# A change to a kernel

A Trainium2 kernel in Tile for eight cores. Each change is traced through the code before it is run; then its result is given, and at the end why.

## The inputs

From the reference program:

~~~python
kernel_name = 'mk_conv_preact_d2_conv_nchw64_r2_425499'
~~~

The reference program's inputs, by name, type and shape, before any split over the cores:

~~~text
x: bfloat16 [16, 32, 128, 128]
L0_conv_att_w1: bfloat16 [17, 32]
L0_conv_bn_gamma: bfloat16 [17]
L0_conv_bn_beta: bfloat16 [17]
L0_conv_att_w2: bfloat16 [4, 17]
L0_conv_weight: bfloat16 [4, 32, 1, 3, 3]
L0_conv_conv1_w: bfloat16 [32, 32]
L0_conv_conv1_b: bfloat16 [32]
L1_conv_w_hidden: bfloat16 [192, 32]
L1_conv_w_dw: bfloat16 [192, 1, 3, 3]
L1_conv_norm_w: bfloat16 [64]
L1_conv_norm_b: bfloat16 [64]
L1_conv_w_out: bfloat16 [32, 64]
~~~

## The kernel

This version passes the check below.

~~~python
import numpy as np
import ml_dtypes
import concourse.bass as bass
import concourse.tile as tile
from concourse import mybir
from concourse.libnrt import (
    PhysicalAddress,
    get_dma_mask_from_physical,
    logical_to_physical_core_id,
)
F32 = mybir.dt.float32
BF16 = mybir.dt.bfloat16
AF = mybir.ActivationFunctionType
ALU = mybir.AluOpType
AX = mybir.AxisListType
GN_EPS = 1e-5
LN_EPS = 1e-5
BN_EPS = 1e-5
def input_shard_spec():
    return {"x": (("core_a", "core_b", "hbm"), None, None, None)}
def _dft_tables():
    py, px = np.meshgrid(np.arange(8), np.arange(8), indexing="ij")
    aq, ak, ci = [], [], []
    done = set()
    for ky in range(8):
        for kx in range(8):
            if (ky, kx) in done:
                continue
            done.add((ky, kx))
            done.add(((-ky) % 8, (-kx) % 8))
            th = 2 * np.pi * (ky * py + kx * px) / 8
            re, im = np.cos(th).ravel(), -np.sin(th).ravel()
            if ky % 4 == 0 and kx % 4 == 0:
                aq.append(re)
                ak.append(re)
                ci.append(re / 64)
                continue
            aq += [re, im, re, im]
            ak += [re, im, im, re]
            ci += [2 * re / 64, -2 * re / 64, 2 * im / 64, 2 * im / 64]
    pad = 128 - len(aq)
    z = [np.zeros(64)] * pad
    return np.array(aq + z), np.array(ak + z), np.array(ci + z)
def _constants():
    aq, ak, ci = _dft_tables()
    fq = np.concatenate([aq.T, aq.T], 0)
    fk = np.concatenate([ak.T, ak.T], 0)
    blk = np.kron(np.eye(2), np.ones((64, 64)))
    cent = np.eye(128) - blk / 64
    ones = np.kron(np.eye(2), np.ones((64, 32))) / 64
    bf = np.concatenate([fq, fk, ci, cent, ones, np.eye(128)], 1)
    sel = np.kron(np.ones((4, 4)), np.eye(32)) / 4
    f32 = np.concatenate([sel, np.eye(128)], 1)
    return bf.astype(ml_dtypes.bfloat16), f32.astype(np.float32)
def kernel(tc, ins, outs):
    nc = tc.nc
    out = outs[0]
    x = ins["x"]
    cbf_np, cf_np = _constants()
    cbf_d = nc.inline_tensor(cbf_np, name="dft_consts")
    cf_d = nc.inline_tensor(cf_np, name="sel_consts")
    import contextlib
    import itertools
    with contextlib.ExitStack() as es:
        E = es.enter_context
        const = E(tc.tile_pool(name="const", bufs=1))
        big = E(tc.tile_pool(name="big", bufs=2))
        mid = E(tc.tile_pool(name="mid", bufs=2))
        work = E(tc.tile_pool(name="work", bufs=3))
        small = E(tc.tile_pool(name="small", bufs=2))
        psum = E(tc.tile_pool(name="ps", bufs=1, space=bass.MemoryType.PSUM))
        dram = E(tc.tile_pool(name="dram", bufs=1, space=bass.MemoryType.DRAM))
        turn = [0]
        def ps(bank=None):
            if bank is None:
                bank = turn[0]
                turn[0] = (bank + 1) % 8
            return psum.tile([128, 512], F32, name=f"ps{bank}", tag=f"ps{bank}")
        gath = dram.tile([16, 32, 128, 128], BF16, name="gath")
        x4 = [mid.tile([128, 4, 10, 128], BF16, name="x4", tag="x4") for _ in range(2)]
        cbf = const.tile([128, cbf_np.shape[1]], BF16, name="cbf")
        cf = const.tile([128, 256], F32, name="cf")
        XS, XR, XW = 32 * 128 * 128, 128, 128
        xa = x[:, :, :, :]
        def load_x4(b):
            t = x4[b]
            def rows(s, g, n, r, k):
                off = xa.offset + b * XS + (s * 32 + g * 8 - 1 + r) * XR
                return bass.AP(xa.tensor, off, [[8 * XR, n], [128 * XR, 32], [1, k * XW]])
            for s in (1, 2):
                nc.sync.dma_start(t[:, s].rearrange("p r w -> p (r w)"), rows(s, 0, 4, 0, 10))
            nc.sync.dma_start(t[32:128, 0].rearrange("p r w -> p (r w)"), rows(0, 1, 3, 0, 10))
            nc.sync.dma_start(t[0:32, 0, 1:10].rearrange("p r w -> p (r w)"), rows(0, 0, 1, 1, 9))
            nc.sync.dma_start(t[0:96, 3].rearrange("p r w -> p (r w)"), rows(3, 0, 3, 0, 10))
            nc.sync.dma_start(t[96:128, 3, 0:9].rearrange("p r w -> p (r w)"), rows(3, 3, 1, 0, 9))
        eps = const.tile([128, 1], F32, name="eps")
        nc.vector.memset(eps[:], GN_EPS)
        for t in x4:
            nc.vector.memset(t[0:32, 0, 0, :], 0.0)
            nc.vector.memset(t[96:128, 3, 9, :], 0.0)
        load_x4(0)
        aw1_b = const.tile([32, 17], BF16, name="aw1_b")
        nc.scalar.dma_start(cf[:], cf_d[:, :])
        nc.scalar.dma_start(aw1_b[:], ins["L0_conv_att_w1"].rearrange("h c -> c h"))
        nc.scalar.preload_act_table_set("natural_log_exp_and_others")
        wk_b = const.tile([32, 37], BF16, name="wk_b")
        c1_b = const.tile([32, 32], BF16, name="c1_b")
        aw2_b = const.tile([17, 6], BF16, name="aw2_b")
        def col(name):
            return ins[name].rearrange("(h a) -> h a", a=1)
        nc.gpsimd.dma_start(c1_b[:], ins["L0_conv_conv1_w"][:, :])
        nc.gpsimd.dma_start(
            wk_b[:, 0:36].rearrange("c (k t) -> c k t", k=4),
            ins["L0_conv_weight"].rearrange("k c a i j -> c k (a i j)"),
        )
        nc.gpsimd.dma_start(wk_b[:, 36:37], col("L0_conv_conv1_b"))
        nc.gpsimd.dma_start(aw2_b[:, 0:4], ins["L0_conv_att_w2"].rearrange("k h -> h k"))
        nc.gpsimd.dma_start(aw2_b[:, 4:5], col("L0_conv_bn_gamma"))
        nc.gpsimd.dma_start(aw2_b[:, 5:6], col("L0_conv_bn_beta"))
        load_x4(1)
        nc.sync.dma_start(cbf[:], cbf_d[:, :])
        wh = const.tile([96, 2, 32], BF16, name="wh")
        wd = const.tile([96, 2, 9], BF16, name="wd")
        wo_b = const.tile([32, 64], BF16, name="wo_b")
        nwb_b = const.tile([64, 2], BF16, name="nwb_b")
        nc.gpsimd.dma_start(wh[:], ins["L1_conv_w_hidden"].rearrange("(h o) c -> o h c", h=2))
        nc.gpsimd.dma_start(
            wd[:], ins["L1_conv_w_dw"].rearrange("(h o) a i j -> o h (a i j)", h=2)
        )
        nc.gpsimd.dma_start(wo_b[:], ins["L1_conv_w_out"][:, :])
        nc.gpsimd.dma_start(nwb_b[:, 0:1], col("L1_conv_norm_w"))
        nc.gpsimd.dma_start(nwb_b[:, 1:2], col("L1_conv_norm_b"))
        fq, fk = cbf[:, 0:128], cbf[:, 128:256]
        ci = cbf[:, 256:320]
        cent = cbf[:, 320:448]
        ones = cbf[:, 448:512]
        identb = cbf[:, 512:640]
        sel, ident = cf[:, 0:128], cf[:, 128:256]
        def f32_of(t, name):
            f = const.tile(list(t.shape), F32, name=name)
            nc.scalar.copy(f[:], t[:])
            return f
        def l0_params():
            c1r = const.tile([32, 4, 32], F32, name="c1r")
            nc.scalar.copy(c1r[:], c1_b[:].unsqueeze(1).to_broadcast([32, 4, 32]))
            p = ps(4)
            nc.tensor.matmul(
                p[:, 0:32], c1r[:].rearrange("o g c -> o (g c)"), ident[0:32, 0:32], start=True, stop=True
            )
            c1T = const.tile([128, 32], F32, name="c1T")
            nc.scalar.copy(c1T[:], p[:, 0:32])
            wkf = f32_of(wk_b, "wkf")
            p = ps(5)
            nc.tensor.matmul(p[:, 0:37], sel[0:32, :], wkf[:], start=True, stop=True)
            wk = const.tile([128, 37], F32, name="wk")
            nc.scalar.activation(wk[:], p[:, 0:37], AF.Copy, scale=4.0)
            aw1 = f32_of(aw1_b, "aw1")
            aw2 = const.tile([17, 6], F32, name="aw2")
            nc.scalar.activation(aw2[:, 0:4], aw2_b[:, 0:4], AF.Copy, scale=1.0 / 30.0)
            nc.scalar.activation(aw2[:, 4:5], aw2_b[:, 4:5], AF.Copy, scale=float(1.0 / np.sqrt(1.0 + BN_EPS)))
            nc.scalar.copy(aw2[:, 5:6], aw2_b[:, 5:6])
            return c1T, wk, aw1, aw2
        def l1_params():
            whs = const.tile([96, 2, 9, 32], BF16, name="whs")
            for h in range(2):
                nc.gpsimd.tensor_tensor(
                    whs[:, h],
                    wh[:, h, :].unsqueeze(1).to_broadcast([96, 9, 32]),
                    wd[:, h, :].unsqueeze(2).to_broadcast([96, 9, 32]),
                    op=ALU.mult,
                )
            w1 = const.tile([96, 3, 192], BF16, name="w1")
            for h in range(2):
                p = ps(4 + h)
                for dy in range(3):
                    nc.tensor.matmul(
                        p[0:96, dy * 96 : dy * 96 + 96],
                        whs[:, h, dy * 3 : dy * 3 + 3, :].rearrange("o j c -> o (j c)"),
                        identb[0:96, 0:96],
                        start=True,
                        stop=True,
                    )
                nc.scalar.copy(
                    w1[:, :, h * 96 : h * 96 + 96],
                    p[0:96, 0:288].rearrange("p (d o) -> p d o", d=3),
                )
            p = ps(6)
            for h in range(2):
                O = slice(h * 64, h * 64 + 64)
                nc.tensor.matmul(p[O, 0:32], wo_b[:], identb[0:32, 0:32], start=True, stop=True,
                                 tile_position=(0, h * 64), skip_group_check=True)
                nc.tensor.matmul(p[O, 32:34], identb[0:64, 0:64], nwb_b[:], start=True, stop=True,
                                 tile_position=(0, h * 64), skip_group_check=True)
            nwr = const.tile([128, 34], F32, name="nwr")
            nc.scalar.copy(nwr[:], p[:, 0:34])
            wn = const.tile([128, 64], BF16, name="wn")
            wb = const.tile([128, 64], BF16, name="wb")
            for i, t in enumerate((wn, wb)):
                nc.gpsimd.memset(t[:], 0.0)
                for h in range(2):
                    P = slice(h * 64, h * 64 + 64)
                    nc.scalar.activation(
                        t[P, h * 32 : h * 32 + 32], nwr[P, 0:32], AF.Copy, scale=nwr[P, 32 + i : 33 + i]
                    )
            return w1, wn, wb
        def gn_scalars(stats, tag, bias=None, bank=None):
            mv = small.tile([128, 2], F32, name="mv", tag=tag + "mv")
            nc.vector.bn_aggr(mv[:], stats[:])
            if bias is not None:
                nc.vector.tensor_tensor(mv[:, 0:1], mv[:, 0:1], bias, op=ALU.add)
            nc.vector.scalar_tensor_tensor(
                mv[:, 1:2], mv[:, 0:1], mv[:, 0:1], mv[:, 1:2], op0=ALU.mult, op1=ALU.add
            )
            p = ps(bank)
            nc.tensor.matmul(p[:, 0:2], sel, mv[:], start=True, stop=True)
            yield
            me = small.tile([128, 2], F32, name="me", tag=tag + "me")
            nc.vector.tensor_copy(me[:], p[:, 0:2])
            var = small.tile([128, 2], F32, name="var", tag=tag + "var")
            nc.vector.scalar_tensor_tensor(
                var[:, 0:1], me[:, 0:1], me[:, 0:1], me[:, 1:2], op0=ALU.mult, op1=ALU.subtract
            )
            r = small.tile([128, 2], F32, name="rn", tag=tag + "rn")
            nc.scalar.activation(var[:, 1:2], var[:, 0:1], AF.Ln, scale=-1.0, bias=eps[:])
            nc.scalar.activation(r[:, 0:1], var[:, 1:2], AF.Exp, scale=-0.5)
            yield
            nc.vector.scalar_tensor_tensor(
                r[:, 1:2], me[:, 0:1], -1.0, r[:, 0:1], op0=ALU.mult, op1=ALU.mult
            )
            return me, r
        def l0_stats(b):
            st = small.tile([128, 8, 6], F32, name="st0", tag="st0")
            def chunk(i):
                s, g = (1, 2, 0, 3)[i // 2], i % 2
                nc.vector.bn_stats(
                    st[:, i, :],
                    x4[b][:, s, 1 + 4 * g : 5 + 4 * g, :].rearrange("p r w -> p (r w)"),
                )
            return st, chunk
        def l0_xn():
            xn = mid.tile([128, 4, 10, 130], BF16, name="xn", tag="xn", bufs=2)
            nc.gpsimd.memset(xn[:, :, :, 0:1], 0.0)
            nc.gpsimd.memset(xn[:, :, :, 129:130], 0.0)
            return xn
        def l0_norm(b, xn, r, s, eng):
            eng.tensor_scalar(
                xn[:, s, :, 1:129], x4[b][:, s], r[:, 0:1], r[:, 1:2], op0=ALU.mult, op1=ALU.add
            )
            if s == 0:
                eng.memset(xn[0:32, 0, 0, :], 0.0)
            elif s == 3:
                eng.memset(xn[96:128, 3, 9, :], 0.0)
        def l0_weights(me, r, bank):
            pooled = small.tile([128, 1], F32, name="pooled", tag="pooled")
            nc.vector.scalar_tensor_tensor(
                pooled[:], me[:, 0:1], r[:, 0:1], r[:, 1:2], op0=ALU.mult, op1=ALU.add
            )
            p = ps(bank)
            nc.tensor.matmul(
                p[0:17, 0:128], aw1[:], pooled[0:32, :].to_broadcast([32, 128]), start=True, stop=True
            )
            ab = small.tile([17, 128], F32, name="att_ab", tag="att_ab")
            nc.scalar.activation(ab[:], p[0:17, 0:128], AF.Relu, scale=aw2[:, 4:5], bias=aw2[:, 5:6])
            sg = small.tile([128, 2], F32, name="sg", tag="sg")
            nc.scalar.activation(sg[:, 0:1], pooled[:], AF.Exp, scale=-1.0)
            yield
            p = ps(bank + 1)
            nc.tensor.matmul(p[:, 0:4], ab[:], aw2[:, 0:4], start=True, stop=True)
            yield
            mx = small.tile([128, 1], F32, name="att_mx", tag="att_mx")
            nc.vector.reduce_max(mx[:], p[:, 0:4], axis=AX.X, negate=True)
            ex = small.tile([128, 4], F32, name="att_ex", tag="att_ex")
            nc.scalar.activation(ex[:], p[:, 0:4], AF.Exp, bias=mx[:], accum_out=sg[:, 1:2])
            yield
            tap = small.tile([128, 9, 4], F32, name="tap", tag="tap")
            nc.vector.tensor_tensor(
                tap[:],
                wk[:, 0:36].rearrange("p (k t) -> p t k", k=4),
                ex[:].unsqueeze(1).to_broadcast([128, 9, 4]),
                op=ALU.mult,
            )
            nc.vector.scalar_tensor_tensor(
                sg[:, 0:1], sg[:, 0:1], 1.0, sg[:, 1:2], op0=ALU.add, op1=ALU.mult
            )
            agg = small.tile([128, 9], F32, name="agg", tag="agg")
            nc.vector.reduce_sum(agg[:], tap[:], axis=AX.X)
            nc.vector.reciprocal(sg[:, 0:1], sg[:, 0:1])
            w0 = small.tile([128, 9, 32], BF16, name="w0", tag="w0")
            nc.vector.scalar_tensor_tensor(
                w0[:],
                c1T[:].unsqueeze(1).to_broadcast([128, 9, 32]),
                sg[:, 0:1],
                agg[:].unsqueeze(2).to_broadcast([128, 9, 32]),
                op0=ALU.mult,
                op1=ALU.mult,
            )
            return w0
        def l0_conv(b, xn, half, pt):
            r0 = half * 4
            for t in (9, 0, 1, 2, 3, 4, 5, 6, 7, 8):
                ky, kx = divmod(t, 3)
                for g in range(4):
                    P = slice(g * 32, g * 32 + 32)
                    for s in range(4):
                        if t == 9:
                            w, src = identb[P, g * 32 : g * 32 + 32], x4[b][P, s, r0 + 1 : r0 + 5, :]
                        else:
                            w, src = w0s[b][P, t, :], xn[P, s, r0 + ky : r0 + ky + 4, kx : kx + 128]
                        nc.tensor.matmul(
                            pt[g][s * 32 : s * 32 + 32, :],
                            w,
                            src,
                            start=(t == 9),
                            stop=(t == 8),
                            tile_position=(g * 32, s * 32),
                        )
                yield
        def l0_out(half, pt, y4, g):
            r0 = g * 8 + half * 4
            nc.scalar.activation(
                y4[:, r0 : r0 + 4, 1:129],
                pt[g][:].rearrange("p (r w) -> p r w", r=4),
                AF.Identity,
                bias=wk[:, 36:37],
            )
        def new_y4():
            y4 = mid.tile([128, 32, 130], BF16, name="y4", tag="y4")
            nc.gpsimd.memset(y4[:, :, 0:1], 0.0)
            nc.gpsimd.memset(y4[:, :, 129:130], 0.0)
            return y4, small.tile([128, 8, 6], F32, name="st1", tag="st1")
        def new_y3():
            y3 = big.tile([96, 16, 130, 8], BF16, name="y3", tag="y3")
            nc.gpsimd.memset(y3[:, :, 0, :], 0.0)
            nc.gpsimd.memset(y3[:, :, 129, :], 0.0)
            return y3
        def l0_yn(y4, r, yn, d, q, n, eng):
            dst = yn[d][:, q * 4 : (q + n) * 4].rearrange("p k r x -> p r k x")
            c0 = d + q * 32
            src = y4[:, :, c0 : c0 + 32 * n].rearrange("p r (k x) -> p r k x", x=8)
            eng.tensor_scalar(dst, src, r[:, 0:1], r[:, 1:2], op0=ALU.mult, op1=ALU.add)
            if d == 0 and q == 0:
                eng.memset(yn[0][:, 0, :, 0:1], 0.0)
            elif d == 2 and q + n == 4:
                eng.memset(yn[2][:, 15, :, 7:8], 0.0)
        def l0_gather(yn, y3, d, q, n, eng):
            K = slice(q * 4, (q + n) * 4)
            for s in range(4):
                eng.dma_start(
                    y3[d * 32 : d * 32 + 32, K, 1 + s * 32 : 33 + s * 32, :],
                    yn[d][s * 32 : s * 32 + 32, K],
                )
        def new_yn():
            return [mid.tile([128, 16, 32, 8], BF16, name="yn", tag=f"yn{d}", bufs=1) for d in range(3)]
        bank = dict(q0=0, q1=1, k0=2, k1=3, inv=4, qk0=5, qk1=0, oc=1, v=6, fin=4, dp=7)
        def next_banks():
            b = dict(bank)
            bank.update(q0=b["qk0"], q1=b["qk1"], inv=b["oc"], qk0=b["v"], qk1=b["qk0"], oc=b["qk1"],
                        v=b["fin"], fin=b["oc"])
        class Step:
            def __init__(self, y3, y4, z, band, cg, half=None):
                self.y3, self.y4, self.z, self.band, self.cg, self.half = y3, y4, z, band, cg, half
                self.qk = work.tile([128, 8, 128], BF16, name="qk", tag="qk", bufs=3)
            def where(self, jj, h):
                if self.half is None:
                    return (2 * jj + h) * 32 + self.band * 8, self.cg * 4
                return (2 * self.half + h) * 32 + self.band * 8, self.cg * 8 + jj * 4
            def conv_qk(self, jj):
                p = ps(bank["qk0" if jj == 0 else "qk1"])
                for k in range(2):
                    for h in range(2):
                        r0, c0 = self.where(jj, h)
                        q = k * 2 + h
                        for dy in range(3):
                            for a in range(2):
                                nc.tensor.matmul(
                                    p[a * 64 : a * 64 + 64, q * 128 : q * 128 + 128],
                                    self.y3[:, c0 + k * 2 + a, r0 + dy : r0 + dy + 8, :].rearrange(
                                        "p r x -> p (r x)"
                                    ),
                                    w1[:, dy, 0:128],
                                    start=(dy == 0),
                                    stop=(dy == 2),
                                    tile_position=(0, a * 64),
                                    skip_group_check=True,
                                )
                nc.scalar.copy(
                    self.qk[:, jj * 4 : jj * 4 + 4, :], p[:].rearrange("p (q c) -> p q c", q=4)
                )
            def conv_v(self):
                p = ps(bank["v"])
                for dy in range(3):
                    for jj in range(2):
                        for h in range(2):
                            r0, c0 = self.where(jj, h)
                            src = self.y3[:, c0 : c0 + 4, r0 + dy : r0 + dy + 8, :]
                            nc.tensor.matmul(
                                p[h * 64 : h * 64 + 64, jj * 256 : jj * 256 + 256],
                                w1[:, dy, 128:192],
                                src.rearrange("p k r x -> p k (r x)"),
                                start=(dy == 0 and jj == 0),
                                stop=(dy == 2),
                                tile_position=(0, h * 64),
                                skip_group_check=True,
                            )
                self.v = work.tile([128, 512], BF16, name="v", tag="v", bufs=5)
                nc.scalar.copy(self.v[:], p[:])
            def dft(self):
                qp = [ps(bank["q0"]), ps(bank["q1"])]
                self.kp = [ps(bank["k0"]), ps(bank["k1"])]
                for i, (pp, f) in enumerate(((qp, fq), (self.kp, fk))):
                    for a in range(2):
                        P = slice(a * 64, a * 64 + 64)
                        nc.tensor.matmul(
                            pp[a][:].rearrange("p (q c) -> p q c", q=8),
                            f[P, :],
                            self.qk[P, :, i * 64 : i * 64 + 64],
                            start=True,
                            stop=True,
                            tile_position=(a * 64, 0),
                        )
                self.qh = work.tile([128, 2, 512], BF16, name="qh", tag="qh", bufs=2)
                for a in range(2):
                    nc.scalar.copy(self.qh[:, a, :], qp[a][:])
                self.prod = work.tile([128, 2, 512], BF16, name="prod", tag="prod", bufs=3)
            def products(self, a):
                nc.vector.tensor_tensor(
                    self.prod[:, a, :], self.kp[a][:], self.qh[:, a, :], op=ALU.mult
                )
            def inverse(self, eng=None):
                p = ps(bank["inv"])
                for jk in range(4):
                    for a in range(2):
                        c0 = jk * 128 + a * 64
                        for h in range(2):
                            h0 = jk * 128 + h * 64
                            nc.tensor.matmul(
                                p[h * 64 : h * 64 + 64, c0 : c0 + 64],
                                self.prod[:, a, h0 : h0 + 64],
                                ci,
                                start=True,
                                stop=True,
                                tile_position=(0, h * 64),
                                skip_group_check=True,
                            )
                self.ob = work.tile([128, 512], BF16, name="ob", tag="ob", bufs=3)
                if eng is None:
                    nc.vector.tensor_copy(self.ob[:], p[:])
                else:
                    eng.copy(self.ob[:], p[:])
            def center_halves(self, banks):
                oc = [ps(b) for b in banks]
                C = [slice(0, 256), slice(256, 512)]
                for i in range(2):
                    for h in range(2):
                        H = slice(h * 64, h * 64 + 64)
                        nc.tensor.matmul(oc[i][H, 0:256], cent[:, H], self.ob[:, C[i]], start=True, stop=True,
                                         tile_position=(0, h * 64), skip_group_check=True)
                for i in range(2):
                    nc.scalar.activation(self.sq[:, C[i]], oc[i][:, 0:256], AF.Square)
                for i in range(2):
                    nc.vector.tensor_tensor(self.g[:, C[i]], oc[i][:, 0:256], self.v[:, C[i]], op=ALU.mult)
            def center(self, split=None):
                self.sq = work.tile([128, 512], BF16, name="sq", tag="sq", bufs=3)
                self.g = work.tile([128, 512], BF16, name="g", tag="g", bufs=3)
                if split:
                    self.center_halves(split)
                    return
                oc = ps(bank["oc"])
                for h in range(2):
                    H = slice(h * 64, h * 64 + 64)
                    nc.tensor.matmul(oc[H], cent[:, H], self.ob[:], start=True, stop=True,
                                     tile_position=(0, h * 64), skip_group_check=True)
                nc.scalar.activation(self.sq[:], oc[:], AF.Square)
                nc.vector.tensor_tensor(self.g[:], oc[:], self.v[:], op=ALU.mult)
            def project(self):
                self.project_sums()
                self.rstd()
            def project_sums(self):
                self.fin = ps(bank["fin"])
                self.dp = ps(bank["dp"])
                for dst, w, src in (
                    (self.dp[:, 0:256], wb[:], self.v),
                    (self.dp[:, 256:512], ones, self.sq),
                    (self.fin[:, 0:256], wn[:], self.g),
                ):
                    for jj in range(2):
                        O = slice(jj * 64, jj * 64 + 64)
                        nc.tensor.matmul(
                            dst[O], w, src[:, jj * 256 : jj * 256 + 256],
                            start=True, stop=True, tile_position=(0, jj * 64), skip_group_check=True,
                        )
            def half_mms(self, dst, *terms):
                O = slice(self.cg * 64, self.cg * 64 + 64)
                for m, (w, src) in enumerate(terms):
                    d = dst[O] if len(src.shape) == 2 else dst[O].rearrange("p (k r x) -> p k r x", k=8, r=8)
                    nc.tensor.matmul(d, w, src, start=m == 0, stop=m == len(terms) - 1,
                                     tile_position=(0, O.start), skip_group_check=True)
            def half_gated(self, dst):
                self.half_mms(dst, (wn[:], self.g[:]))
            def half_squares(self, dst):
                self.half_mms(dst, (ones, self.sq[:]))
            def half_rest(self, dst):
                b0, c0, P = self.band * 8, 1 + self.cg * 64, slice(self.half * 64, self.half * 64 + 64)
                res = self.y4[:, b0 : b0 + 8, c0 : c0 + 64].rearrange("p r (k x) -> p k r x", x=8)
                self.half_mms(dst, (wb[:], self.v[:]), (identb[:, P], res))
            def half_z(self, t, rest):
                i, c0 = self.cg * 64, self.cg * 64
                P = slice(self.half * 64, self.half * 64 + 64)
                nc.vector.tensor_tensor(
                    self.z[P, :, c0 : c0 + 64].rearrange("p r (k x) -> p k r x", x=8),
                    t[i : i + 64].rearrange("p (k r x) -> p k r x", k=8, r=8),
                    rest[i : i + 64].rearrange("p (k r x) -> p k r x", k=8, r=8),
                    op=ALU.add,
                )
            def rstd(self):
                rs = work.tile([128, 256], F32, name="rs", tag="rs", bufs=3)
                nc.scalar.activation(rs[:], self.dp[:, 256:512], AF.Ln, bias=eps[:])
                nc.scalar.activation(rs[:], rs[:], AF.Exp, scale=-0.5)
                self.rs = rs
            def finish(self):
                t = work.tile([128, 256], F32, name="t", tag="t", bufs=3)
                nc.vector.tensor_tensor(t[:], self.fin[:, 0:256], self.rs[:], op=ALU.mult)
                nc.vector.tensor_tensor(t[:], t[:], self.dp[:, 0:256], op=ALU.add)
                b0, c0 = self.band * 8, self.cg * 32
                nc.gpsimd.tensor_tensor(
                    self.z[:, :, c0 : c0 + 32].rearrange("p r (k x) -> p k r x", k=4),
                    t[:].rearrange("p (k r x) -> p k r x", k=4, r=8),
                    self.y4[:, b0 : b0 + 8, 1 + c0 : 33 + c0].rearrange("p r (k x) -> p k r x", k=4),
                    op=ALU.add,
                )
        pieces = [(b, band, slice(0, 4)) for b in range(2) for band in range(4)]
        pieces[-1:] = [(1, 3, slice(0, 2)), (1, 3, slice(2, 4))]
        groups = [(2,), (4, 6), (1, 3), (5, 7)]
        few = [(i, j) for i in range(len(pieces) - 3, len(pieces)) for j in range(len(groups))]
        def rows_of(t, piece):
            return t.rearrange("o (s d r) w -> d s o (r w)", s=4, d=4)[piece[1], piece[2]]
        def send(cc, i, z):
            b, band, strips = piece = pieces[i]
            zf = z[:].rearrange("p r w -> p (r w)")
            for arm in tc.SwitchCoreId([mybir.EngineType.Pool, mybir.EngineType.SP]):
                rank = arm.logical % 8
                node0 = arm.logical - rank
                phys = [
                    logical_to_physical_core_id(node0 + r, arm.node_id_4, trn_type="TRN2")
                    for r in range(8)
                ]
                masks = [0] + [get_dma_mask_from_physical(phys[r], phys[0]) for r in range(1, 8)]
                by_group = (i, 0) in few
                if rank == 0:
                    if i == 0:
                        cc.wait_entry_barrier(synchronizes=[gath[:]])
                    queues = itertools.cycle([nc.sync, nc.gpsimd] if by_group else [nc.sync])
                    for k, dst in zip(range(strips.start, strips.stop), rows_of(out[b], piece)):
                        next(queues).dma_start(dst, zf[k * 32 : k * 32 + 32])
                    for j, ranks in enumerate(groups if by_group else [range(1, 8)]):
                        sem = cc.sems[len(pieces) - 3 + few.index((i, j)) if by_group else i]
                        n = sum(masks[r].bit_count() for r in ranks)
                        cc.wait_inc(sem, n, acquire=[rows_of(gath[2 * r + b], piece) for r in ranks])
                        for r in ranks:
                            next(queues).dma_start(
                                rows_of(out[2 * r + b], piece), rows_of(gath[2 * r + b], piece)
                            )
                else:
                    pa = PhysicalAddress.from_phys(phys[0], node_id=arm.node_id_4)
                    j = [rank in ranks for ranks in groups].index(True)
                    cc.remote_dma(
                        rows_of(gath[2 * rank + b], piece),
                        zf[strips.start * 32 : strips.stop * 32],
                        remote_sem=cc.sems[len(pieces) - 3 + few.index((i, j)) if by_group else i],
                        pid=pa.pnc,
                        routing_id=pa.rid,
                        dma_engine_mask=masks[rank],
                    )
        ET = mybir.EngineType
        with tc.manual_schedule(engines={ET.PE, ET.Activation, ET.DVE, ET.SP}):
            def run(gen, fill=lambda: None):
                try:
                    while True:
                        next(gen)
                        fill()
                except StopIteration as e:
                    return e.value
            def take(gen, n):
                for _ in range(n):
                    next(gen)
            ys = [new_y4(), new_y4()]
            y3s = [new_y3(), new_y3()]
            xns = [l0_xn(), l0_xn()]
            c1T, wk, aw1, aw2 = l0_params()
            st0, chunk0 = l0_stats(0)
            st1, chunk1 = l0_stats(1)
            for i in range(8):
                chunk0(i)
            todo = [lambda i=i: chunk1(i) for i in range(8)]
            def fill():
                if todo:
                    todo.pop(0)()
            w0s = {}
            def l0_half(b, half, bank, order):
                p = [ps(bank + g) for g in range(4)]
                conv = l0_conv(b, xns[b], half, p)
                next(conv)
                yield
                run(conv)
                for g, k in zip(range(4), order):
                    yield
                    l0_out(half, p, ys[b][0], g)
                    nc.vector.bn_stats(ys[b][1][:, half * 4 + k, :], p[k][:])
            gn = gn_scalars(st0, "g0", bank=6)
            next(gn)
            fill()
            next(gn)
            fill()
            me, r = run(gn)
            att = l0_weights(me, r, 4)
            next(att)
            l0_norm(0, xns[0], r, 3, nc.gpsimd)
            l0_norm(0, xns[0], r, 0, nc.vector)
            l0_norm(0, xns[0], r, 2, nc.vector)
            next(att)
            half0 = l0_half(0, 0, 0, (1, 0, 3, 2))
            next(half0)
            l0_norm(0, xns[0], r, 1, nc.vector)
            next(att)
            fill()
            w0s[0] = run(att)
            half1 = l0_half(0, 1, 4, (1, 0, 3, 2))
            next(half0)
            take(half1, 2)
            while todo:
                fill()
            gn = gn_scalars(st1, "g0", bank=0)
            next(gn)
            run(half0)
            next(gn)
            take(half1, 2)
            me, r1 = run(gn)
            att = l0_weights(me, r1, 1)
            for s in range(3):
                l0_norm(1, xns[1], r1, s, nc.gpsimd)
            run(half1)
            next(att)
            gn1 = gn_scalars(ys[0][1], "g1", bias=wk[:, 36:37], bank=3)
            next(gn1)
            l0_norm(1, xns[1], r1, 3, nc.vector)
            next(att)
            next(gn1)
            next(att)
            w1, wn, wb = l1_params()
            _, r = run(gn1)
            y4 = ys[0][0]
            yn = new_yn()
            l0_yn(y4, r, yn, 0, 0, 2, nc.vector)
            l0_gather(yn, y3s[0], 0, 0, 2, nc.sync)
            l0_yn(y4, r, yn, 1, 0, 2, nc.vector)
            l0_gather(yn, y3s[0], 1, 0, 2, nc.gpsimd)
            w0s[1] = run(att)
            half0 = l0_half(1, 0, 4, (1, 0, 3, 2))
            half1 = l0_half(1, 1, 0, (1, 0, 3, 2))
            take(half0, 2)
            take(half1, 2)
            l0_yn(y4, r, yn, 2, 0, 2, nc.vector)
            l0_gather(yn, y3s[0], 2, 0, 2, nc.sync)
            for d in range(3):
                l0_yn(y4, r, yn, d, 2, 2, nc.vector)
                l0_gather(yn, y3s[0], d, 2, 2, nc.gpsimd if d == 1 else nc.sync)
            run(half0)
            run(half1)
            y4, sty = ys[1]
            with tc.collective(
                replica_groups=[list(range(8))], shared_outs=[gath[:]], sems=len(pieces) - 3 + len(few)
            ) as cc:
                plan, zs = [], []
                for i, (b, band, strips) in enumerate(pieces):
                    zs.append(None)
                    if strips.stop - strips.start == 4:
                        plan += [(i, b, band, cg, None, cg == 3) for cg in range(4)]
                    else:
                        plan += [(i, b, band, cg, strips.start // 2, cg == 1) for cg in range(2)]
                steps = {}
                N = len(plan)
                def retire(n):
                    steps.pop(n).finish()
                    i, *_, done = plan[n]
                    if done:
                        send(cc, i, zs[i])
                for n in range(N):
                    i, b, band, cg, half, _ = plan[n]
                    if cg == 0:
                        zs[i] = zs[i - 1] if half == 1 else work.tile([128, 8, 128], BF16, name="z", tag="z", bufs=3)
                    new = steps[n] = Step(y3s[b], ys[b][0], zs[i], band, cg, half)
                    prev, old, last, done = (steps.get(n - k) for k in (1, 2, 3, 4))
                    if prev:
                        prev.dft()
                    if old:
                        old.inverse()
                    if done:
                        retire(n - 4)
                    if prev:
                        prev.products(0)
                        prev.products(1)
                    new.conv_qk(0)
                    new.conv_qk(1)
                    if n == N - 1:
                        break
                    if old:
                        old.center()
                    new.conv_v()
                    if last:
                        last.project()
                    next_banks()
                    if n == 0:
                        gn1 = gn_scalars(sty, "g1", bias=wk[:, 36:37], bank=bank["dp"])
                        next(gn1)
                        yn = new_yn()
                    if n == 1:
                        next(gn1)
                    if n == 2:
                        _, r = run(gn1)
                    if 2 <= n <= 13:
                        q, d = divmod(n - 2, 3)
                        l0_yn(y4, r, yn, d, q, 1, nc.vector)
                        if q % 2 == 1:
                            l0_gather(yn, y3s[1], d, q - 1, 2, nc.sync)
                free = [bank[k] for k in ("inv", "dp", "q1", "k0", "k1", "qk0", "q0")]
                def use(*names):
                    for k in names:
                        bank[k] = free.pop(0)
                    return [bank[k] for k in names]
                def pair_rs(e2):
                    rs = work.tile([128, 512], F32, name="rsh", tag="rsh", bufs=2)
                    nc.scalar.activation(rs[:], e2[:], AF.Ln, bias=eps[:])
                    nc.scalar.activation(rs[:], rs[:], AF.Exp, scale=-0.5)
                    return rs
                def pair_t(a, rs):
                    t = work.tile([128, 512], F32, name="th", tag="th", bufs=2)
                    nc.vector.tensor_tensor(t[:], a[:], rs[:], op=ALU.mult)
                    return t
                s0, s1, s2, s3 = (steps[N - 4 + k] for k in range(4))
                oc1 = use("oc")
                s1.center()
                (ba,), (be,) = use("fin"), use("dp")
                a, e2 = ps(ba), ps(be)
                s0.half_squares(e2)
                s0.half_gated(a)
                qs, ks = use("q0", "q1"), use("k0", "k1")
                s3.dft()
                s1.half_squares(e2)
                rs = pair_rs(e2)
                s3.products(0)
                s3.products(1)
                free += qs[0:1]
                inv2 = use("inv")
                s2.inverse()
                s1.half_gated(a)
                s3.conv_v()
                vb = [bank["v"]]
                rest = ps(oc1[0])
                s0.half_rest(rest)
                s1.half_rest(rest)
                t = pair_t(a, rs)
                s0.half_z(t, rest)
                free += qs[1:2]
                inv3 = use("inv")
                s3.inverse(nc.scalar)
                free += inv2
                oc2 = use("oc")
                s2.center()
                s3.center(ks)
                s1.half_z(t, rest)
                send(cc, len(pieces) - 2, s1.z)
                rest = ps(be)
                s2.half_rest(rest)
                s3.half_rest(rest)
                e2 = ps(inv3[0])
                s2.half_squares(e2)
                s3.half_squares(e2)
                rs = pair_rs(e2)
                a = ps(vb[0])
                s2.half_gated(a)
                s3.half_gated(a)
                t = pair_t(a, rs)
                s2.half_z(t, rest)
                s3.half_z(t, rest)
                send(cc, len(pieces) - 1, s3.z)
~~~

## The check

Each version is built for the chip and then run in the instruction-level simulator with its race detector on. The run must end, and the outputs must be finite and agree with the reference within bounds. A version can fail by a data race, a semaphore race, a deadlock, NaN or inf, wrong values, a read of memory that it has not written, or a refusal by the build. The simulator fills memory that was never written with NaN and refuses most reads of bytes that still belong to an earlier tile. Tile gives a tile its slot at its first write; tiles of one tag take their slots in the order in which the code first writes them, while other ready work may be reordered; a deadlock over slots is found when the kernel is built.

## Change 1, to the kernel above

~~~diff
--- before.py
+++ after.py
@@ -171,7 +171,7 @@
                 )
             w1 = const.tile([96, 3, 192], BF16, name="w1")
             for h in range(2):
-                p = ps(4 + h)
+                p = ps(6 + h)
                 for dy in range(3):
                     nc.tensor.matmul(
                         p[0:96, dy * 96 : dy * 96 + 96],
@@ -184,7 +184,7 @@
                     w1[:, :, h * 96 : h * 96 + 96],
                     p[0:96, 0:288].rearrange("p (d o) -> p d o", d=3),
                 )
-            p = ps(6)
+            p = ps(4)
             for h in range(2):
                 O = slice(h * 64, h * 64 + 64)
                 nc.tensor.matmul(p[O, 0:32], wo_b[:], identb[0:32, 0:32], start=True, stop=True,
@@ -242,13 +242,13 @@
             nc.gpsimd.memset(xn[:, :, :, 0:1], 0.0)
             nc.gpsimd.memset(xn[:, :, :, 129:130], 0.0)
             return xn
-        def l0_norm(b, xn, r, s, eng):
+        def l0_norm(b, xn, r, s, eng, lo=0, hi=10):
             eng.tensor_scalar(
-                xn[:, s, :, 1:129], x4[b][:, s], r[:, 0:1], r[:, 1:2], op0=ALU.mult, op1=ALU.add
-            )
-            if s == 0:
+                xn[:, s, lo:hi, 1:129], x4[b][:, s, lo:hi], r[:, 0:1], r[:, 1:2], op0=ALU.mult, op1=ALU.add
+            )
+            if s == 0 and lo == 0:
                 eng.memset(xn[0:32, 0, 0, :], 0.0)
-            elif s == 3:
+            elif s == 3 and hi == 10:
                 eng.memset(xn[96:128, 3, 9, :], 0.0)
         def l0_weights(me, r, bank):
             pooled = small.tile([128, 1], F32, name="pooled", tag="pooled")
@@ -598,14 +598,12 @@
             w0s = {}
             def l0_half(b, half, bank, order):
                 p = [ps(bank + g) for g in range(4)]
-                conv = l0_conv(b, xns[b], half, p)
-                next(conv)
-                yield
-                run(conv)
+                yield from l0_conv(b, xns[b], half, p)
                 for g, k in zip(range(4), order):
+                    l0_out(half, p, ys[b][0], g)
+                    if b == 0:
+                        nc.vector.bn_stats(ys[b][1][:, half * 4 + k, :], p[k][:])
                     yield
-                    l0_out(half, p, ys[b][0], g)
-                    nc.vector.bn_stats(ys[b][1][:, half * 4 + k, :], p[k][:])
             gn = gn_scalars(st0, "g0", bank=6)
             next(gn)
             fill()
@@ -623,44 +621,48 @@
             l0_norm(0, xns[0], r, 1, nc.vector)
             next(att)
             fill()
+            w1, wn, wb = l1_params()
             w0s[0] = run(att)
-            half1 = l0_half(0, 1, 4, (1, 0, 3, 2))
-            next(half0)
-            take(half1, 2)
             while todo:
                 fill()
-            gn = gn_scalars(st1, "g0", bank=0)
+            take(half0, 8)
+            gn = gn_scalars(st1, "g0", bank=4)
             next(gn)
-            run(half0)
+            take(half0, 1)
             next(gn)
+            half1 = l0_half(0, 1, 4, (1, 0, 3, 2))
+            take(half1, 4)
+            take(half0, 2)
+            me, r1 = run(gn)
+            att = l0_weights(me, r1, 0)
+            take(half0, 2)
+            next(att)
+            take(half1, 5)
+            next(att)
+            take(half1, 1)
+            for s in range(4):
+                l0_norm(1, xns[1], r1, s, nc.gpsimd, 0, 6)
+            for s in range(4):
+                l0_norm(1, xns[1], r1, s, nc.gpsimd, 6, 10)
+            next(att)
             take(half1, 2)
-            me, r1 = run(gn)
-            att = l0_weights(me, r1, 1)
-            for s in range(3):
-                l0_norm(1, xns[1], r1, s, nc.gpsimd)
+            w0s[1] = run(att)
             run(half1)
-            next(att)
-            gn1 = gn_scalars(ys[0][1], "g1", bias=wk[:, 36:37], bank=3)
+            half0 = l0_half(1, 0, 0, (1, 0, 3, 2))
+            take(half0, 2)
+            gn1 = gn_scalars(ys[0][1], "g1", bias=wk[:, 36:37], bank=7)
             next(gn1)
-            l0_norm(1, xns[1], r1, 3, nc.vector)
-            next(att)
+            take(half0, 8)
             next(gn1)
-            next(att)
-            w1, wn, wb = l1_params()
             _, r = run(gn1)
             y4 = ys[0][0]
             yn = new_yn()
-            l0_yn(y4, r, yn, 0, 0, 2, nc.vector)
-            l0_gather(yn, y3s[0], 0, 0, 2, nc.sync)
-            l0_yn(y4, r, yn, 1, 0, 2, nc.vector)
-            l0_gather(yn, y3s[0], 1, 0, 2, nc.gpsimd)
-            w0s[1] = run(att)
-            half0 = l0_half(1, 0, 4, (1, 0, 3, 2))
-            half1 = l0_half(1, 1, 0, (1, 0, 3, 2))
-            take(half0, 2)
-            take(half1, 2)
-            l0_yn(y4, r, yn, 2, 0, 2, nc.vector)
-            l0_gather(yn, y3s[0], 2, 0, 2, nc.sync)
+            for q in range(2):
+                for d in range(3):
+                    l0_yn(y4, r, yn, d, q, 1, nc.vector)
+                    l0_gather(yn, y3s[0], d, q, 1, nc.gpsimd if d == 1 else nc.sync)
+            half1 = l0_half(1, 1, 4, (1, 0, 3, 2))
+            take(half1, 10)
             for d in range(3):
                 l0_yn(y4, r, yn, d, 2, 2, nc.vector)
                 l0_gather(yn, y3s[0], d, 2, 2, nc.gpsimd if d == 1 else nc.sync)
@@ -709,19 +711,22 @@
                     if last:
                         last.project()
                     next_banks()
-                    if n == 0:
-                        gn1 = gn_scalars(sty, "g1", bias=wk[:, 36:37], bank=bank["dp"])
+                    if n < 4:
+                        for k in (2 * n, 2 * n + 1):
+                            nc.vector.bn_stats(sty[:, k, :], y4[:, 4 * k : 4 * k + 4, 1:129])
+                    if n == 3:
+                        gn1 = gn_scalars(sty, "g1", bank=bank["dp"])
                         next(gn1)
                         yn = new_yn()
-                    if n == 1:
+                    if n == 4:
                         next(gn1)
-                    if n == 2:
+                    if n == 5:
                         _, r = run(gn1)
-                    if 2 <= n <= 13:
-                        q, d = divmod(n - 2, 3)
-                        l0_yn(y4, r, yn, d, q, 1, nc.vector)
-                        if q % 2 == 1:
-                            l0_gather(yn, y3s[1], d, q - 1, 2, nc.sync)
+                    if 6 <= n <= 11:
+                        for q, d in (divmod(2 * n - 12, 3), divmod(2 * n - 11, 3)):
+                            l0_yn(y4, r, yn, d, q, 1, nc.vector)
+                            if q % 2 == 1:
+                                l0_gather(yn, y3s[1], d, q - 1, 2, nc.sync)
                 free = [bank[k] for k in ("inv", "dp", "q1", "k0", "k1", "qk0", "q0")]
                 def use(*names):
                     for k in names:
~~~

### Trace

**Step 1. Hunks in diff order.**
- `l1_params`: the `w1` products move from banks 4, 5 to `ps(6 + h)`, which is 6, 7. The projection weights move from bank 6 to 4.
- `l0_norm`: gains `lo`, `hi` (rows of `xn` and `x4`); the border memsets become conditional on them too.
- `l0_half`: `yield from l0_conv` gives ten yields, then an output and a yield for each of four groups; `bn_stats` from PSUM only for b = 0.
- Prologue: `l1_params` moves earlier; halves, `gn`, `att`, `gn1` are re-interleaved over banks 0 to 7; the first gathers become single q pieces.
- Step loop: `sty` is now filled by `bn_stats` over SBUF `y4` at n = 0 to 3; `gn1` starts at n = 3 on `bank["dp"]` without `bias`, continues at n = 4 and 5; `l0_yn` runs at n = 6 to 11, two per trip.

**Step 2. Does `l1_params` find its banks free?** Bank 6 was last used by `gn_scalars(st0, "g0", bank=6)`, whose only reader `nc.vector.tensor_copy(me[:], p[:, 0:2])` is in the second `next(gn)`, earlier in the code. Bank 7 has no earlier tile. Bank 4 held the first attention product, read by the Relu into `ab`, also earlier. The `w1` copies and the `nwr` copy are issued inside the function, so 4, 6 and 7 are released there. Nothing hangs here.

**Step 3. Do the split norms cover the rows?** For b = 1 the calls are 0:6 then 6:10, so rows 0 to 9 are all written. With s = 0, `lo == 0` holds only in the first call, which wrote row 0, so the memset follows it. With s = 3, `hi == 10` holds only in the second, which wrote row 9. Half 0 reads rows up to 0 + 2 + 3 = 5 and half 1 rows 4 to 9. Columns 0 and 129 come from `l0_xn`. The borders are right.

**Step 4. Prologue banks by hand.** `next(half0)` does t = 9 on banks 0 to 3; `w0s[0]` is set before `take(half0, 8)`, which does t = 0 to 7. `gn` writes bank 4 (the `nwr` reader is past). `take(half0, 1)` does t = 8. `next(gn)` reads bank 4. Then `take(half1, 4)` opens 4 to 7, whose old readers are all earlier. Two calls `take(half0, 2)` issue outputs 0, 1 and 2, 3 with stats in order 1, 0, 3, 2, so banks 0 to 3 are read before `att` writes bank 0 and bank 1. `take(half1, 5)` and `take(half1, 1)` bring half 1 to ten yields; `run(att)` sets `w0s[1]` after the third `next(att)`; `run(half1)` ends banks 4 to 7. The new half 0 of b = 1 takes 0 to 3, after the readers of the attention tiles. `gn1` uses bank 7, read by `next(gn1)` before `half1` reopens 4 to 7. No first write in this stretch precedes a reader it needs. Weight tag `w0` has two slots for two tiles.

**Step 5. Are the gathers complete?** q = 0 and 1 with n = 1, then q = 2 with n = 2, give K = 0:4, 4:8, 8:16. The left border is zeroed at d = 0, q = 0, and the right at d = 2, q + n = 4. In the loop, n = 6 gives divmod(0, 3) and divmod(1, 3); n = 11 gives divmod(10, 3) = (3, 1) and divmod(11, 3) = (3, 2). All twelve pairs appear, and the gather at odd q covers q − 1 and q. `y3s[1]` is first read at n = 16. Complete.

**Step 6. Do the new statistics mean the same?** `y4` already has the bias from `l0_out`, so dropping `bias` in `gn1` matches. k = 0 to 7 covers rows 0 to 31, columns 1:129, 512 values each; all eight slots of `sty` are written by n = 3, ahead of `bn_aggr`. Whether the builder takes the three-dimensional input of `bn_stats` the Trainium skill does not say, and the printed lines show no rule against it. Values look right up to bf16 rounding.

**Step 7. Is bank 7 free when `gn1` starts at n = 3?** `bank` has `dp=7`, and `next_banks` never updates `dp`. At n = 3 `last = steps.get(0)` exists, so `last.project()` runs first: `self.dp = ps(bank["dp"])`, bank 7, written by the matmuls of step 0. Its readers are `rstd` on ScalarE, issued at once, and in `finish`:
`nc.vector.tensor_tensor(t[:], t[:], self.dp[:, 0:256], op=ALU.add)`.
`finish` of step 0 comes only from `retire(n - 4)` at n = 4. Then, still at n = 3, `gn_scalars(sty, "g1", bank=bank["dp"])` and `next(gn1)` issue `nc.tensor.matmul(p[:, 0:2], sel, mv[:], ...)` into a new tile of tag `ps7`. The pool has `bufs=1`, so this first write waits for the release of step 0's `dp`, hence for `finish` of step 0. In the old code `gn1` wrote bank 7 at n = 0, three trips ahead of the first projection.

**Step 8. Can `finish` run without that matmul?** The block is `tc.manual_schedule(engines={ET.PE, ET.Activation, ET.DVE, ET.SP})`, so PE and DVE keep code order. At n = 4 the order is `prev.dft()`, `old.inverse()` (step 2), then `retire(0)`. `old.inverse()` has `eng=None`: its PE matmuls are followed by `nc.vector.tensor_copy(self.ob[:], p[:])` on DVE. The chain:
- PE: the `gn1` matmul of n = 3 waits for the release of step 0's `dp`;
- PE: the inverse matmuls of step 2 stand behind it;
- DVE: the copy into `ob` waits for those matmuls;
- DVE: `finish` of step 0 stands behind that copy, and the release of `dp` needs it.

That is a closed cycle. Could another engine break it? `finish` has both `dp` and `fin` reads on `nc.vector`, and only one slot exists for the tag. Nothing does.

**Step 9. Other places in the loop.** At n = 4 `steps[1].project()` writes bank 7 before the second `next(gn1)` reads the `gn1` tile. That reader, the `me` copy on DVE, does not itself depend on the projection, so this is a delay rather than a second proven cycle. The tail's `free` list is unaltered.

**Step 10. Weighing.** The prologue traces cleanly. The statistics moved to n = 3 put a tile of tag `ps7` between the projection of step 0 and its `finish`, and fixed PE and DVE order closes the loop on every schedule. The cycle is over slots, so the build should meet it before any value is computed. The remaining doubt is that the builder might object to the `bn_stats` operand first. The forecast is a deadlock.

Verdict before the run: it deadlocks (chance of passing: 4 in 100).

### Result

The version deadlocked.

~~~text
concourse.bass_interp.DeadlockException: Deadlock detected!
Tile ps7_1469 (needed by I-1470, InstMatmult from kernel.py::215) is waiting for a slot of tag 'ps7' (without tag= or offset=, a tile's tag is its name) of pool 'ps' (bufs=1); all of that tag's slots are held by ps7_1454.
If the tiles on a line above must be live at the same time, raise bufs= for their tag or give some of them another tag.
Core 0, ins I-1480, InstMatmult from kernel.py::413 deadlocked waiting for instruction I-1470, InstMatmult from kernel.py::215 to start in instruction I-1480
Core 0, ins I-1481, InstMatmult from kernel.py::413 deadlocked waiting for instruction I-1480, InstMatmult from kernel.py::413 to start in instruction I-1481
Core 0, ins I-1482, InstMatmult from kernel.py::413 deadlocked waiting for instruction I-1481, InstMatmult from kernel.py::413 to start in instruction I-1482
Core 0, ins I-1485, InstTensorCopy from kernel.py::423 deadlocked waiting for instruction I-1480, InstMatmult from kernel.py::413 to complete in instruction I-1485
Core 0, ins I-1486, InstTensorCopy from kernel.py::423 deadlocked waiting for instruction I-1481, InstMatmult from kernel.py::413 to complete in instruction I-1486
Core 0, ins I-1486, InstTensorCopy from kernel.py::423 deadlocked waiting for instruction I-1485, InstTensorCopy from kernel.py::423 to start in instruction I-1486
Core 0, ins I-1489, InstMatmult from kernel.py::436 deadlocked waiting for instruction I-1483, InstMatmult from kernel.py::413 to start in instruction I-1489
Core 0, ins I-1490, InstMatmult from kernel.py::436 deadlocked waiting for instruction I-1489, InstMatmult from kernel.py::436 to start in instruction I-1490
Core 0, ins I-1491, InstMatmult from kernel.py::436 deadlocked waiting for instruction I-1489, InstMatmult fro
~~~

## Trying a fix

Steps 7 and 8 found it: ps7_1454 is step 0's `dp`, and I-1470 (line 215) is the `gn1` matmul. PE already stops at `prev.dft()` (413), ahead of the inverse (436). The statistics need a released bank, read before its next writer; the message is cut.

~~~diff
--- before.py
+++ after.py
@@ -716,9 +716,8 @@
                             nc.vector.bn_stats(sty[:, k, :], y4[:, 4 * k : 4 * k + 4, 1:129])
                     if n == 3:
-                        gn1 = gn_scalars(sty, "g1", bank=bank["dp"])
+                        gn1 = gn_scalars(sty, "g1", bank=bank["inv"])
+                        next(gn1)
                         next(gn1)
                         yn = new_yn()
-                    if n == 4:
-                        next(gn1)
                     if n == 5:
                         _, r = run(gn1)
~~~

After `next_banks()` at n = 3, `inv` is bank 6. Its last tile is the centre product of step 1, whose two readers are already issued. The second `next(gn1)` now issues the `me` copy before the inverse of n = 4 reopens bank 6, so no reader stands behind its writer. The bank count stays at eight. The remaining risk is the strided `bn_stats` input or a race in the rearranged prologue, which the deadlock would have hidden; a pass is likely. Chance of passing: 84 in 100.

The patched version passed the check.

The pass confirms that `bank["inv"]` is free here and that the rest builds and agrees with the reference; a chip has not run it. In the cause, "PE already stops at `prev.dft()`" is false: PE stops at I-1470, and line 413 waits behind it. The patch cures the fault for the check. It gives up the trip between `gn1`'s matmul and its read. By the code, `bank["q1"]` would also do.

## Why change 1 failed

The deciding rule is one slot per PSUM tag, released only after the last reader of its tile; it comes from `bufs=1`, the message and the fixed engine order. Before the change, `gn1` wrote bank 7 at n = 0 and read it at n = 1, before the first projection at n = 3, so the two uses never overlapped. That the wait ends at `finish` comes from the code.

On a chip. The build stops while the instructions are being ordered, so no program exists and nothing reaches a chip.

The trace in hindsight. The forecast was right. Steps 7 and 8 decided it, and both hold. Step 8 did not spell out the dft matmuls and the two `qh` copies, which stand behind the same matmul and leave the cycle as traced. Step 6's open doubt, the three-dimensional `bn_stats` operand, is settled for the check: the patched version keeps that line and passes. Step 9's delay, the read of the `gn1` tile after step 1's projection, is gone in the patched version, which reads at n = 3 from another bank; whether it would have been harmless was not run.

To carry over. When a borrowed one-slot PSUM tag is moved to a later trip of a pipelined loop in manual order, list the trips on which the tag's regular owners write it and on which their last readers are issued. A borrower whose write comes after one owner's last reader, and whose own read comes before the next owner's first write, is safe. Any other placement is a deadlock only where the reader that frees the tag stands behind the write that waits for it; otherwise, as in step 9, it is a wait. If the old tag has no such gap on that trip, look for a tag that has one.
